# A change to a kernel

A Trainium2 kernel in Tile. Each change is traced through the code before it is run; then its result is given, and at the end why.

## The inputs

From the reference program:

~~~python
kernel_name = 'mk_macaron_d1_jaxref_r8_032874'
_drawn_inputs = setup_inputs
def setup_inputs(seed: int=0):
    np.random.seed(seed)
    _w = jnp.asarray
    def _L0_attn_setup():
        import jax, jax.numpy as jnp
        import numpy as np
        BATCH, SEQ, D_MODEL, N_HEADS, D_HEAD = (2, 256, 256, 16, 128)
        ATTN_SCALE = np.sqrt(D_HEAD).astype(np.float32)
        IGNORE = jnp.float32(-100000.0)
        key = jax.random.key(seed)
        ks = jax.random.split(key, 5)
        init = 1.0 / np.sqrt(D_MODEL)
        return {'x': jax.random.normal(ks[0], (BATCH, SEQ, D_MODEL), jnp.float32), 'W_Q': jax.random.normal(ks[1], (N_HEADS, D_MODEL, D_HEAD), jnp.float32) * init, 'W_K': jax.random.normal(ks[2], (N_HEADS, D_MODEL, D_HEAD), jnp.float32) * init, 'W_V': jax.random.normal(ks[3], (N_HEADS, D_MODEL, D_HEAD), jnp.float32) * init, 'W_O': jax.random.normal(ks[4], (N_HEADS, D_HEAD, D_MODEL), jnp.float32) * init, 'b_Q': jnp.zeros((N_HEADS, D_HEAD), jnp.float32), 'b_K': jnp.zeros((N_HEADS, D_HEAD), jnp.float32), 'b_V': jnp.zeros((N_HEADS, D_HEAD), jnp.float32), 'b_O': jnp.zeros((D_MODEL,), jnp.float32)}
    _L0_attn_in = _L0_attn_setup()
    def _L0_ffn_setup():
        import jax, jax.numpy as jnp
        import numpy as np
        H = 256
        E = 8
        TOP_K = 2
        I_MOE = 176
        I_SH = 704
        BS, NT = (2, 64)
        key = jax.random.key(seed)
        ks = jax.random.split(key, 7)
        s = lambda d: (1.0 / np.sqrt(d)).astype(np.float32)
        return {'hidden_states': jax.random.normal(ks[0], (BS, NT, H), jnp.float32), 'gate_w': jax.random.normal(ks[1], (E, H), jnp.float32) * s(H), 'w1': jax.random.normal(ks[2], (E, 2 * I_MOE, H), jnp.float32) * s(H), 'w2': jax.random.normal(ks[3], (E, H, I_MOE), jnp.float32) * s(I_MOE), 'shared_gate_up_w': jax.random.normal(ks[4], (2 * I_SH, H), jnp.float32) * s(H), 'shared_down_w': jax.random.normal(ks[5], (H, I_SH), jnp.float32) * s(I_SH), 'shared_gate_w': jax.random.normal(ks[6], (1, H), jnp.float32) * s(H)}
    _L0_ffn_in = _L0_ffn_setup()
    _d = {'L0_attn_x': _L0_attn_in['x'], 'L0_attn_W_Q': _L0_attn_in['W_Q'], 'L0_attn_W_K': _L0_attn_in['W_K'], 'L0_attn_W_V': _L0_attn_in['W_V'], 'L0_attn_W_O': _L0_attn_in['W_O'], 'L0_attn_b_Q': _L0_attn_in['b_Q'], 'L0_attn_b_K': _L0_attn_in['b_K'], 'L0_attn_b_V': _L0_attn_in['b_V'], 'L0_attn_b_O': _L0_attn_in['b_O'], 'L0_ffn_gate_w': _L0_ffn_in['gate_w'], 'L0_ffn_w1': _L0_ffn_in['w1'], 'L0_ffn_w2': _L0_ffn_in['w2'], 'L0_ffn_shared_gate_up_w': _L0_ffn_in['shared_gate_up_w'], 'L0_ffn_shared_down_w': _L0_ffn_in['shared_down_w'], 'L0_ffn_shared_gate_w': _L0_ffn_in['shared_gate_w']}
    _x0 = _d['L0_attn_x']
    _d['L0_attn_x'] = jax.random.normal(jax.random.fold_in(jax.random.key(seed), 1), (4, 256, 256), dtype=_x0.dtype)
    del _x0
    return _d
def setup_inputs(seed=0):
    import zlib
    import numpy as np
    out = dict(_drawn_inputs(seed))
    spreads = {'L0_attn_b_Q': (0.0, 0.1),
     'L0_attn_b_K': (0.0, 0.1),
     'L0_attn_b_V': (0.0, 0.1),
     'L0_attn_b_O': (0.0, 0.1)}
    factors = {}
    for name, (base, spread) in spreads.items():
        noise = np.random.default_rng([zlib.crc32(name.encode()), seed]).standard_normal(out[name].shape)
        drawn = base * np.exp(spread * noise) if base else spread * noise
        out[name] = jnp.asarray(drawn.astype(out[name].dtype))
    for name, factor in factors.items():
        out[name] = (out[name] * factor).astype(out[name].dtype)
    return out
~~~

## The kernel

This version passes the check below. Parts that the changes do not touch are left out, as marked.

~~~python
import math
from contextlib import ExitStack
import concourse.bass as bass
import concourse.tile as tile
from concourse import mybir
from concourse.masks import make_identity
from concourse._compat import with_exitstack
F32 = mybir.dt.float32
F32R = mybir.dt.float32r
BF16 = mybir.dt.bfloat16
I32 = mybir.dt.int32
AF = mybir.ActivationFunctionType
ALU = mybir.AluOpType
AX = mybir.AxisListType
P = 128
B, S, D = 4, 256, 256
H, DH = 16, 128
E, IM, ISH = 8, 176, 704
NT = B * S // P
TPB = 4
NB = NT // TPB
TB = TPB * P
DC = D // P
GU = 2 * IM
REST = IM - P
HALF = 64
NSC = ISH // P
# ... lines 28 to 39 stand in the diff
    ctx: ExitStack,
    tc: tile.TileContext,
    x,
    w_route,
    w_gu,
    w_down,
    w_sgu,
    w_sdown,
    w_heads,
# ... lines 49 to 52 left out
):
    nc = tc.nc
    const = ctx.enter_context(tc.tile_pool(name="const", bufs=1))
    work = ctx.enter_context(tc.tile_pool(name="work", bufs=2))
    small = ctx.enter_context(tc.tile_pool(name="small", bufs=1))
    psum = ctx.enter_context(tc.tile_pool(name="psum", bufs=2, space=bass.MemoryType.PSUM))
    dram = ctx.enter_context(tc.tile_pool(name="dram", bufs=1, space=bass.MemoryType.DRAM))
    def ps_a(name):
        return psum.tile([P, 512], F32, tag="a", name=name, bufs=4)
    def ps_b(name):
# ... lines 63 to 70 stand in the diff
        size = math.prod(shape)
        if dtype == BF16:
            size //= 2
        v = area[:, start : start + size]
        if dtype is not None:
            v = v.bitcast(dtype)
        if len(shape) == 2:
            v = v.rearrange("p (a b) -> p a b", b=shape[1])
        elif len(shape) == 3:
            v = v.rearrange("p (a b c) -> p a b c", b=shape[1], c=shape[2])
        return v
    W = DC * GH * DH
    m = {}
    def area(name, phase, size, dtype):
        return work.tile([P, size], dtype, tag=name, name=f"{name}_{phase}", bufs=1)
    def area_a(phase):
        t = area("area_a", phase, E * DC * GU, F32R)
# ... lines 88 to 95 left out
    def area_b(phase):
        t1 = area("area_b1", phase, 6 * TB, F32R)
        t2 = area("area_b2", phase, 5 * TB, F32 if phase == 2 else F32R)
        if phase != 2:
            m["hid"] = [carve((t1, t2)[i // 6], i % 6 * TB, [TB]) for i in range(11)]
            return
        m["wqk1"] = [[carve(t1, (q * 2 + i) * W, [DC, GH * DH]) for i in range(2)] for q in range(2)]
        m["z"].append([carve(t1, 4 * W + i * TB, [TB]) for i in range(2)])
        m["v"] = [carve(t2, 2 * b * TB, [TPB, GH * DH]) for b in range(2)]
        m["aT"] = [carve(t2, 4 * TB, [3 * P])]
    def area_c(phase):
        t1 = area("area_c1", phase, 2688, F32 if phase == 2 else F32R)
        t2 = area("area_c2", phase, 1536, F32)
        if phase == 2:
            m["q"] = [carve(t1, b * TB, [TB]) for b in range(2)]
            m["k"] = [carve(t1, (2 + b) * TB, [TB]) for b in range(2)]
            m["aT"].append(carve(t1, 4 * TB, [3 * P]))
            m["s"] = [carve(t2, b * 3 * P, [3, P]) for b in range(4)]
            return
# ... lines 115 to 122 stand in the diff
        m["at"] = carve(t2, 1024, [2, NT, E])
    xt = [keep(f"x{blk}", [P, TPB, D]) for blk in range(NB)]
    def load_x(blk, t0, t1):
        rows = slice((blk * TPB + t0) * P, (blk * TPB + t1) * P)
        nc.sync.dma_start(xt[blk][:, t0:t1, :], x[rows, :].rearrange("(t p) d -> p t d", p=P))
    cst = keep("cst", [P, sum(CONSTS.values())])
    part, at = {}, 0
    for name, size in CONSTS.items():
        part[name] = cst[:, at : at + size]
        at += size
    ident = part["ident"]
# ... lines 134 to 149 stand in the diff
    def router_weights():
        raw = staged("wr_raw", [P, DC, E + 1], w_route, nc.sync)
        split(raw, wr[0][:, :, : E + 1], wr[1][:, :, : E + 1])
    wsgu = [keep(f"wsgu{i}", [P, 11, DC, P], F32R) for i in range(2)]
    def sgu_weights(c):
        n = slice(c, min(c + 2, 11))
        raw = staged(f"sgu{c}", [P, n.stop - n.start, DC, P], w_sgu[:, n], nc.sync)
        split(raw, wsgu[0][:, n], wsgu[1][:, n])
    wsdown = [keep(f"wsdown{i}", [P, NSC + 1, D], F32R) for i in range(2)]
    def sdown_weights(c):
        n = slice(c, c + 2)
        raw = staged(f"sdown{c}", [P, 2, D], w_sdown[:, n], nc.sync)
        split(raw, wsdown[0][:, n], wsdown[1][:, n])
    one8 = keep("one8", [P, E])
    nc.gpsimd.memset(one8, 1.0)
    ones = keep("ones", [P, P], BF16)
    nc.gpsimd.memset(ones, 1.0)
    hid = [keep(f"hid{i}", [P, 2 * P]) for i in range(2)]
# ... lines 168 to 171 left out
    before = keep("before", [P, P], BF16)
    def gu_weights(n, e, lo_eng):
        raw = staged(f"w1_{n}_{e}", [P, DC * GU], w_gu[:, e, :], nc.sync)
        if n == 1:
            nc.scalar.copy(w1hi[:, e], raw)
        lo_eng.tensor_tensor(m["w1lo"][:, e], raw, w1hi[:, e], ALU.subtract)
    def down_weights(e, lo_eng):
        raw = staged(f"w2_{e}", [P, 2, D], w_down[e], nc.sync)
        split(raw, w2[0][:, e], w2[1][:, e], lo_eng)
    def passes(ps, ws, xs, start, stop):
        for i, (a, b) in enumerate(((0, 0), (0, 1), (1, 0))):
            nc.tensor.matmul(ps, ws[a], xs[b], start=start and i == 0, stop=stop and i == 2)
# ... lines 184 to 186 left out
    def stats(blk, n, tt):
        nm = f"{n}_{blk}"
        if tt == 0:
            mvs[blk] = small.tile([P, TPB, 2], F32, tag="mv", name=f"mv_{nm}", bufs=2)
        st = small.tile([P, 6], F32, tag="st", name=f"st_{nm}_{tt}", bufs=4)
        nc.vector.bn_stats(st, xt[blk][:, tt, :])
        return lambda: nc.vector.bn_aggr(mvs[blk][:, tt, :], st)
    def root(blk, n):
        rss[blk] = rs = small.tile([P, TPB], F32, tag="rs", name=f"rs_{n}_{blk}", bufs=2)
        nc.vector.tensor_scalar(rs, mvs[blk][:, :, 1], LN_EPS, None, ALU.add)
        nc.gpsimd.tensor_tensor(rs, rs, half, ALU.pow)
    def measure(blk, n):
        for f in [stats(blk, n, tt) for tt in range(TPB)]:
            f()
        root(blk, n)
    def norm(blk, n):
        xn[n, blk] = t = work.tile([P, TPB, D], F32, tag="xn", name=f"xn_{n}_{blk}", bufs=1)
        for tt in range(TPB):
            nc.vector.tensor_scalar(
                t[:, tt, :], xt[blk][:, tt, :], mvs[blk][:, tt, 0:1], rss[blk][:, tt : tt + 1],
                ALU.subtract, ALU.mult,
# ... lines 208 to 214 stand in the diff
        for dc in range(DC):
            for tt in range(TPB):
                nc.tensor.transpose(
                    pts[dc][:, tt * P : (tt + 1) * P], xn[n, blk][:, tt, dc * P : (dc + 1) * P], ident
                )
            nc.scalar.copy(xT[blk][0][:, dc, :], pts[dc])
            nc.vector.tensor_tensor(xT[blk][1][:, dc, :], pts[dc], xT[blk][0][:, dc, :], ALU.subtract)
    lg = {}
    lT = {}
    def stat(n, name, shape=(P, NT), dt=F32):
        return small.tile(list(shape), dt, tag=name, name=f"{name}_{n}")
    def logits(blk, n):
        pl = ps_b(f"pl_{n}_{blk}")
# ... lines 228 to 234 stand in the diff
        pt = ps_b(f"plt_{n}_{blk}")
        for tt in range(TPB):
            nc.tensor.transpose(
                pt[:, tt * 16 : tt * 16 + E + 1], lT[blk][: E + 1, tt * P : (tt + 1) * P],
                ident[: E + 1, : E + 1],
            )
        nc.vector.tensor_copy(
            lg[n][:, blk * TPB : (blk + 1) * TPB, :],
            pt[:, : TPB * 16].rearrange("p (t e) -> p t e", e=16)[:, :, : E + 1],
        )
    def route(n):
        lo = lg[n][:, :, :E]
        oh = stat(n, "oh", (P, 2, NT, E))
        gates = stat(n, "gates", (P, 3, NT))
        def spread(t):
            return t.unsqueeze(2).to_broadcast([P, NT, E])
        def first_max(src, k, oh_k):
            m = stat(n, f"m{k}")
            nc.vector.tensor_reduce(m, src, AX.X, ALU.max)
            eq = stat(n, "eq", (P, NT, E))
            nc.vector.tensor_tensor(eq, src, spread(m), ALU.is_equal)
            nc.vector.tensor_mul(eq, eq, rank)
            r = stat(n, "r")
            nc.vector.tensor_reduce(r, eq, AX.X, ALU.max)
# ... lines 259 to 264 stand in the diff
        both = stat(n, "both", (P, NT + 1, E), BF16)
        nc.vector.memset(both[:, NT, :], 0.0)
        nc.vector.tensor_tensor(both[:, :NT, :], oh[:, 0], oh[:, 1], ALU.add)
        nc.vector.tensor_sub(gates[:, 0, :], m1, m2)
        nc.vector.tensor_sub(gates[:, 1, :], m2, m1)
        nc.vector.tensor_copy(gates[:, 2, :], lg[n][:, :, E])
        nc.scalar.activation(gates, gates, AF.Tanh, scale=0.5)
        nc.vector.tensor_scalar(gates, gates, 0.25, 0.25, ALU.mult, ALU.add)
        yield gates, None, None
        pr = ps_b(f"pr_{n}")
        nc.tensor.matmul(
            pr[:, : (NT + 1) * E], before, both.rearrange("p t e -> p (t e)"), start=True, stop=False
        )
        for t in range(NT):
            nc.tensor.matmul(
                pr[:, (t + 1) * E : (NT + 1) * E].rearrange("p (t e) -> p t e", e=E),
                ones,
                both[:, t : t + 1, :].to_broadcast([P, NT - t, E]),
# ... lines 283 to 288 left out
        nc.vector.tensor_tensor(
            more, pr3[:, NT, :].unsqueeze(2).to_broadcast([P, E, NT]), thr, ALU.is_gt
        )
        nt_e = stat(n, "nt_e", (P, E))
        nc.vector.tensor_reduce(nt_e, more, AX.X, ALU.add)
        end = stat(n, "end", (P, E))
        nc.vector.tensor_tensor_scan(end, one8, nt_e, 0.0, ALU.mult, ALU.add)
        first = stat(n, "first", (P, E))
        nc.vector.tensor_sub(first, end, nt_e)
        nc.vector.scalar_tensor_tensor(
            rk, first.unsqueeze(1).to_broadcast([P, NT, E]), float(P), pr3[:, :NT, :],
            ALU.mult, ALU.add,
        )
        atk = m["at"]
        nc.vector.tensor_tensor(
            atk, oh, rk.unsqueeze(1).to_broadcast([P, 2, NT, E]), ALU.mult
        )
# ... lines 306 to 311 stand in the diff
        nc.vector.tensor_scalar(split_i[:, 1], slot_i, P - 1, None, ALU.bitwise_and)
# ... lines 313 to 321 stand in the diff
                place[:, ts].unsqueeze(2).to_broadcast([P, NT, P]),
                part["iota"].unsqueeze(1).to_broadcast([P, NT, P]),
                ALU.is_equal,
            )
        past = m["past"]
        nc.vector.tensor_tensor(
            past, parts[:, 0].unsqueeze(2).to_broadcast([P, 2 * NT, J]),
# ... lines 329 to 341 stand in the diff
            nc.tensor.matmul(
# ... lines 343 to 353 stand in the diff
            part["edge"][0:1].unsqueeze(2).to_broadcast([1, J, E]), ALU.is_le,
        )
        ex = stat(n, "ex", (1, J))
# ... lines 357 to 377 stand in the diff
        nc.scalar.copy(t[0], pt3)
        nc.vector.tensor_tensor(t[1], pt3, t[0], ALU.subtract)
    w1f = w1hi.rearrange("p e i -> p (e i)")
    w2f = [w.rearrange("p e c d -> p (e c d)") for w in w2]
    chosen = {}
    def expert_b(n, j, expert):
        if j % 4 == 0:
            n4 = min(4, SLOT_TILES - j)
            _, vals = nc.values_load_multi_w_load_instructions(
                expert[0:1, j : j + n4], engines=[mybir.EngineType.PE], min_val=0, max_val=E - 1,
                skip_runtime_bounds_check_because="a count of ones, cut at E - 1",
# ... lines 389 to 392 left out
        pg = ps_a(f"pg_{n}_{j}")
        for dc in range(DC):
# ... lines 395 to 403 left out
        nc.vector.tensor_mul(
            h[:, P:].rearrange("p (i r) -> p i r", i=2)[:, :, :REST],
            sl[:, P:].unsqueeze(1).to_broadcast([P, 2, REST]),
            pg[:, IM + P : GU].unsqueeze(1).to_broadcast([P, 2, REST]),
        )
    def expert_c(n, j):
        ph = ps_c(f"ph_{n}_{j}")
        for c in range(2):
            nc.tensor.transpose(
                ph[:, c * P : (c + 1) * P], hid[j % 2][:, c * P : (c + 1) * P], ident
            )
        t = m["hT"][j % 3]
        nc.scalar.copy(t.rearrange("p c t -> p (c t)"), ph[:, : 2 * P])
        nc.vector.tensor_tensor(m["hL"][j % 3], ph[:, :P], t[:, 0, :], ALU.subtract)
        nc.vector.tensor_tensor(t[HALF:, 1, :], ph[HALF:, P : 2 * P], t[HALF:, 1, :], ALU.subtract)
    def expert_d(n, j):
        e = chosen[j]
        py = ps_a(f"py_{n}_{j}")
        at = [bass.ds(e * (2 * D) + c * D, D) for c in range(2)]
        t = m["hT"][j % 3]
# ... lines 424 to 485 stand in the diff
        for i in range(2):
            nc.tensor.matmul(
                po[:, :D], m["hid"][0][:, cols], wsdown[i][:, NSC, :], start=i == 0, stop=False
            )
        for c in range(NSC):
            passes(
                po[:, :D], [t[:, cols] for t in m["hid"][2 * c + 1 : 2 * c + 3]],
                [w[:, c, :] for w in wsdown], False, c == NSC - 1,
            )
        xx = xt[blk][:, tt, :]
        t = blk * TPB + tt
        nc.vector.scalar_tensor_tensor(xx, po[:, :D], gates[:, 2, t : t + 1], xx, ALU.mult, ALU.add)
    bqkv = keep("bqkv", [P, 3, H])
    bq, bk, bv = (bqkv[:, i, :] for i in range(3))
    bo = keep("bo", [P, D])
    def biases():
        nc.sync.dma_start(bqkv, b_qkv)
        nc.sync.dma_start(bo, b_o.partition_broadcast(P))
# ... lines 504 to 512 stand in the diff
        h = g * GH + j
        w = m[f"wqk{g % 2}"]["qk".index(name)]
        pp = ps_a(f"p{name}_{blk}_{h}")
        for dc in range(DC):
            passes(
                pp, [t[:, dc, j * DH : (j + 1) * DH] for t in w], [t[:, dc, :] for t in xT[blk]],
                dc == 0, dc == DC - 1,
            )
        if name == "q":
            nc.scalar.activation(m["q"][i % 2], pp, AF.Identity, bias=bq[:, h : h + 1])
        else:
            nc.vector.tensor_scalar(m["k"][i % 2], pp, bk[:, h : h + 1], None, ALU.add)
    def values(i, b):
        g, blk, _ = units[i]
        pv = ps_a(f"pv_{blk}_{g}_{b}")
        for k in range(2):
            cols = slice((2 * b + k) * P, (2 * b + k + 1) * P)
# ... lines 530 to 538 left out
    def scores(i, b):
        o = b * S
        nm = f"{i}_{b}"
        q, k = m["q"][i % 2], m["k"][i % 2]
        ps = ps_b(f"ps_{nm}")
# ... lines 544 to 567 left out
    def turn_scores(i, b):
        pt = ps_c(f"pt_{i}_{b}")
# ... lines 570 to 577 left out
        g, blk, j = units[i]
# ... lines 579 to 590 left out
    def project_out(i, b):
        g, blk, _ = units[i]
# ... lines 593 to 600 left out
        xx = xt[blk][:, 2 * b : 2 * b + 2, :].rearrange("p t d -> p (t d)")
        nc.vector.tensor_add(xx, po, xx)
    def attention_step(i, extra=()):
        extra = dict(extra)
# ... lines 605 to 624 left out
                values(nxt, b)
        others(0)
        turn_scores(i, 0)
        turn_scores(i, 1)
        do(3)
        others(1)
        do(4)
        weigh(i)
# ... lines 633 to 660 stand in the diff
            "turn": lambda blk: turn(blk, n),
            "logits": lambda blk: logits(blk, n),
            "lturn": lambda blk: logits_turn(blk, n),
            "route": lambda _: routing(),
            "fetch": lambda _: first_fetches(),
            "a": lambda j: expert_a(n, j),
        }
        def planned(plan):
            return {
# ... lines 670 to 692 stand in the diff
        return plan
    def heads(g, *names):
        return [lambda n=n: load_head(g, n) for n in names]
    def splits(g, *names):
        return [lambda n=n: split_head(g, n) for n in names]
    for area_x in (area_a, area_b, area_c):
        area_x(1)
    load_x(0, 0, 2)
    load_x(0, 2, 4)
    measure(0, 1)
# ... lines 703 to 754 stand in the diff
    project(0, "k")
    values(0, 0)
    for tt in range(TPB):
        state1["come"](TPB + tt)
# ... lines 759 to 773 stand in the diff
                1: [(2, splits(g + 1, "k")), (5, heads(g + 1, "v"))],
                2: [(2, splits(g + 1, "v"))],
                3: [],
            }[r])
        if g > 0 and r == 0:
            also(extra, [(4, heads(g, "o"))])
        if g > 0 and r == 1:
            also(extra, [(1, splits(g, "o"))])
        if i == last:
            extra = {
# ... lines 784 to 830 stand in the diff
    from concourse.bass_utils import run_bass_kernel_spmd
    a = {n.removeprefix("L0_"): np.asarray(v) for n, v in inputs.items()}
    w1 = a["ffn_w1"].transpose(2, 0, 1)
    w1 = w1.reshape(DC, P, E, GU).transpose(1, 2, 0, 3)
    sgu = a["ffn_shared_gate_up_w"]
    g, u = sgu[:ISH], sgu[ISH:]
    n = NSC * P
    chunks = np.stack([g[:n].reshape(NSC, P, D), u[:n].reshape(NSC, P, D)], axis=1)
    sgu = np.concatenate([chunks.reshape(2 * n, D), g[n:], u[n:]], axis=0)
    sgu = sgu.reshape(2 * NSC + 1, P, DC, P).transpose(3, 0, 2, 1)
    route = np.concatenate([a["ffn_gate_w"], a["ffn_shared_gate_w"]], axis=0)
    w2 = a["ffn_w2"].transpose(0, 2, 1)
    rest = np.pad(w2[:, P:], ((0, 0), (0, HALF - REST), (0, 0)))
    down = np.stack([w2[:, :P], np.concatenate([rest, rest], axis=1)], axis=2)
    sdown = a["ffn_shared_down_w"].T
    sdown = np.concatenate([sdown, sdown[n:]], axis=0).reshape(NSC + 1, P, D).transpose(1, 0, 2)
    heads = [
# ... lines 848 to 851 left out
    heads = np.stack(heads, axis=1)
    arrays = {
        "x": a["attn_x"].reshape(B * S, D),
        "w_route": route.T.reshape(DC, P, E + 1).transpose(1, 0, 2),
        "w_gu": w1.reshape(P, E, DC * GU),
# ... lines 857 to 859 left out
        "w_heads": heads,
        "b_qkv": np.stack([a[f"attn_b_{n}"].T for n in "QKV"], axis=1),
        "b_o": a["attn_b_O"],
    }
    row = np.arange(P)
    consts = {
        "ident": np.eye(P),
        "before": row[:, None] < row[None, :],
        "iota": np.tile(row, (P, 1)),
        "mask": np.concatenate([NEG * (row[:, None] < row[None, :] - o) for o in (0, P, 0)], axis=1),
# ... lines 870 to 876 stand in the diff
    nc = bacc.Bacc("TRN2", target_bir_lowering=False, num_devices=1)
    args = [
        nc.dram_tensor(n, v.shape, mybir.dt.from_np(v.dtype), kind="ExternalInput").ap()
# ... lines 880 to 886 stand in the diff
~~~

## The check

Each version is built for the chip and then run in the instruction-level simulator with its race detector on. The run must end, and the outputs must be finite and agree with the reference within bounds. A version can fail by a data race, a semaphore race, a deadlock, NaN or inf, wrong values, a read of memory that it has not written, or a refusal by the build. The simulator fills memory that was never written with NaN and refuses most reads of bytes that still belong to an earlier tile. Tile gives a tile its slot at its first write; tiles of one tag take their slots in the order in which the code first writes them, while other ready work may be reordered; a deadlock over slots is found when the kernel is built.

## Change 1, to the kernel above

~~~diff
--- before.py
+++ after.py
@@ -28,12 +28,17 @@
 GH = 2
 NG = H // GH
 SLOT_TILES = 2 * NT + E - 1
+STEPS = 2 * (11 + TPB)
+SPAN = 2 * B * S
+XG = 6
+STAGES = 4
 NEG = -1.0e30
 LN_EPS = 1e-5
 SCALE = 1.0 / math.sqrt(DH)
 CONSTS = {
     "ident": P, "before": P, "iota": P, "mask": 3 * P, "rank": NT * E, "thr": E * NT,
-    "edge": SLOT_TILES, "tok": 2 * NT,
+    "edge": SLOT_TILES, "tok": 1 + 2 * NT,
+    "spare": SLOT_TILES,
 }
 @with_exitstack
 def tile_macaron(
@@ -63,8 +68,8 @@
         return psum.tile([P, 512], F32, tag="b", name=name)
     def ps_c(name):
         return psum.tile([P, 512], F32, tag="c", name=name)
-    normed = dram.tile([B * S, D], F32, name="normed")
-    results = dram.tile([SLOT_TILES * P, D], F32, name="results")
+    normed = dram.tile([B * S + 1, D], F32, name="normed")
+    results = dram.tile([1 + 2 * SPAN + SLOT_TILES * P, D], F32, name="results")
     def keep(name, shape, dtype=F32):
         return const.tile(list(shape), dtype, tag=name, name=name)
     def carve(area, start, shape, dtype=None):
@@ -115,8 +120,8 @@
         m["xgT"] = [[carve(t1, (b * 2 + i) * D, [DC, P]) for i in range(2)] for b in range(3)]
         m["hT"] = [carve(t1, 1536 + b * 384, [2, P]) for b in range(3)]
         m["hL"] = [carve(t1, 1536 + b * 384 + 256, [P]) for b in range(3)]
-        m["xg"] = [carve(t2, b * D, [D]) for b in range(4)]
-        m["y"] = [carve(t2, 1024 + b * D, [D]) for b in range(2)]
+        m["xg"] = [carve(t2, b * D, [D]) for b in range(XG)]
+        m["back"] = [carve(t2, b * 2 * D, [2, D]) for b in range(XG // 2)]
         J = SLOT_TILES
         m["past"] = carve(t2, 0, [2 * NT, J])
         m["here"] = carve(t2, 2 * NT * J, [2, 2 * NT, J], BF16)
@@ -134,16 +139,18 @@
     mask = part["mask"].rearrange("p (b k) -> p b k", k=P)
     rank = part["rank"].rearrange("p (t e) -> p t e", e=E)
     thr = part["thr"].rearrange("p (e j) -> p e j", e=E)
-    tok = part["tok"].rearrange("p (i t) -> p i t", i=2)
+    spare = part["spare"]
     def split(raw, hi, lo, lo_eng=None):
         nc.scalar.copy(hi, raw)
         (lo_eng or nc.vector).tensor_tensor(lo, raw, hi, ALU.subtract)
     def staged(name, shape, src, queue):
-        t = work.tile(shape, F32, tag="stage", name=name, bufs=3)
+        t = work.tile(shape, F32, tag="stage", name=name, bufs=STAGES)
         queue.dma_start(t, src)
         return t
     half = keep("half", [P, TPB])
     nc.gpsimd.memset(half, -0.5)
+    zero = keep("zero", [1, D])
+    nc.gpsimd.memset(zero, 0.0)
     wr = [keep(f"wr{i}", [P, DC, P], F32R) for i in range(2)]
     for i in range(2):
         nc.gpsimd.memset(wr[i].bitcast(F32), 0.0)
@@ -208,7 +215,7 @@
             )
         if n != 2:
             nc.sync.dma_start(
-                normed[blk * TB : (blk + 1) * TB, :].rearrange("(t p) d -> p t d", p=P), t
+                normed[1 + blk * TB : 1 + (blk + 1) * TB, :].rearrange("(t p) d -> p t d", p=P), t
             )
     def turn(blk, n):
         pts = [ps_b(f"lnp_{n}_{blk}_{dc}") for dc in range(DC)]
@@ -228,7 +235,7 @@
         for dc in range(DC):
             passes(pl, [w[:, dc, :] for w in wr], [t[:, dc, :] for t in xT[blk]], dc == 0, dc == DC - 1)
         lT[blk] = work.tile([P, TB], F32, tag="h", name=f"lT_{n}_{blk}")
-        nc.vector.tensor_copy(lT[blk][: E + 1, :], pl[: E + 1, :])
+        nc.scalar.copy(lT[blk][: E + 1, :], pl[: E + 1, :])
     def logits_turn(blk, n):
         if blk == 0:
             lg[n] = stat(n, "lg", (P, NT, E + 1))
@@ -259,6 +266,7 @@
             nc.vector.tensor_tensor(oh_k, eq, spread(r), ALU.is_equal)
             return m
         m1 = first_max(lo, 1, oh[:, 0])
+        yield gates, None, None
         rest = stat(n, "rest", (P, NT, E))
         nc.vector.scalar_tensor_tensor(rest, oh[:, 0], -3.0e38, lo, ALU.mult, ALU.add)
         m2 = first_max(rest, 2, oh[:, 1])
@@ -306,6 +314,7 @@
         slot_i = stat(n, "slot_i", (P, 2 * NT), I32)
         with nc.allow_low_precision("whole numbers below 4096"):
             nc.vector.tensor_reduce(slot_i, atk.rearrange("p k t e -> p (k t) e"), AX.X, ALU.add)
+        yield gates, None, None
         J = SLOT_TILES
         split_i = stat(n, "split_i", (P, 2, 2 * NT), I32)
         nc.vector.tensor_scalar(split_i[:, 0], slot_i, 7, None, ALU.logical_shift_right)
@@ -313,9 +322,10 @@
         parts = stat(n, "parts", (P, 2, 2 * NT))
         nc.vector.tensor_copy(parts, split_i)
         place = parts[:, 1]
-        yield gates, None, None
         lanes = work.tile([P, 2 * NT, P], BF16, tag="xn", name=f"lanes_{n}", bufs=1)
         for k in range(2):
+            if k:
+                yield gates, None, None
             ts = slice(k * NT, (k + 1) * NT)
             nc.vector.tensor_tensor(
                 lanes[:, ts, :],
@@ -329,13 +339,10 @@
             part["edge"].unsqueeze(1).to_broadcast([P, 2 * NT, J]), ALU.is_equal,
         )
         here = m["here"]
-        nc.vector.tensor_scalar(here[:, 0], past, tok[:, 0, 0:1], None, ALU.mult)
-        for k in range(2):
-            ts = slice(k * NT, (k + 1) * NT)
-            nc.vector.tensor_tensor(
-                here[:, 1, ts, :], past[:, ts], tok[:, 1, :].unsqueeze(2).to_broadcast([P, NT, J]),
-                ALU.mult,
-            )
+        nc.vector.tensor_scalar(here[:, 0], past, part["tok"][:, 0:1], None, ALU.mult)
+        nc.vector.tensor_tensor(
+            here[:, 1], past, part["tok"][:, 1:].unsqueeze(2).to_broadcast([P, 2 * NT, J]), ALU.mult
+        )
         yield gates, None, None
         pi = ps_b(f"pi_{n}")
         for t in range(2 * NT):
@@ -343,11 +350,20 @@
                 pi[:, : 2 * J].rearrange("p (i j) -> p i j", i=2),
                 lanes[:, t, :], here[:, :, t, :], start=t == 0, stop=t == 2 * NT - 1,
             )
-        token = stat(n, "token", (P, J), I32)
-        with nc.allow_low_precision("whole numbers below 1024"):
+        row = stat(n, "row", (P, J), I32)
+        with nc.allow_low_precision("whole numbers below 4096"):
             nc.vector.tensor_reduce(
-                token, pi[:, : 2 * J].rearrange("p (i j) -> p j i", i=2), AX.X, ALU.add
-            )
+                row, pi[:, : 2 * J].rearrange("p (i j) -> p j i", i=2), AX.X, ALU.add
+            )
+        source = stat(n, "source", (P, J), I32)
+        nc.vector.tensor_scalar(source, row, SPAN - 1, None, ALU.bitwise_and)
+        yield gates, None, source
+        rowf = stat(n, "rowf", (P, J))
+        nc.vector.tensor_copy(rowf, row)
+        alone = stat(n, "alone", (P, J))
+        nc.vector.scalar_tensor_tensor(alone, rowf, 0.0, spare, ALU.is_equal, ALU.mult)
+        target = stat(n, "target", (P, J), I32)
+        nc.vector.tensor_tensor(target, rowf, alone, ALU.add)
         done = stat(n, "done", (1, J, E))
         nc.vector.tensor_tensor(
             done, end[0:1].unsqueeze(1).to_broadcast([1, J, E]),
@@ -357,21 +373,21 @@
         nc.vector.tensor_reduce(ex, done, AX.X, ALU.add)
         expert = stat(n, "expert", (1, J), I32)
         nc.vector.tensor_scalar(expert, ex, float(E - 1), None, ALU.min)
-        yield gates, (expert, token), slot_i
-    def fetch(j, token):
+        yield gates, (expert, target), source
+    def fetch(j, source):
         nc.gpsimd.indirect_dma_start(
-            out=m["xg"][j % 4],
+            out=m["xg"][j % XG],
             out_offset=None,
             in_=normed[:, :],
-            in_offset=bass.IndirectOffsetOnAxis(ap=token[:, j : j + 1], axis=0),
-            bounds_check=B * S - 1,
+            in_offset=bass.IndirectOffsetOnAxis(ap=source[:, j : j + 1], axis=0),
+            bounds_check=B * S,
             oob_is_err=True,
         )
     def expert_a(n, j):
         pt = ps_b(f"pxg_{n}_{j}")
         for dc in range(DC):
             nc.tensor.transpose(
-                pt[:, dc * P : (dc + 1) * P], m["xg"][j % 4][:, dc * P : (dc + 1) * P], ident
+                pt[:, dc * P : (dc + 1) * P], m["xg"][j % XG][:, dc * P : (dc + 1) * P], ident
             )
         pt3 = pt[:, :D].rearrange("p (c t) -> p c t", c=DC)
         t = m["xgT"][j % 3]
@@ -424,62 +440,81 @@
         passes(py[:, :D], (t[:, 0, :], m["hL"][j % 3]), [w[:, at[0]] for w in w2f], True, False)
         for i in range(2):
             nc.tensor.matmul(py[:, :D], t[:, 1, :], w2f[i][:, at[1]], start=False, stop=i == 1)
-        nc.scalar.copy(m["y"][j % 2], py[:, :D])
-        nc.sync.dma_start(results[j * P : (j + 1) * P, :], m["y"][j % 2])
+        ys[j] = work.tile([P, D], F32, tag="stage", name=f"y_{n}_{j}", bufs=STAGES)
+        nc.scalar.copy(ys[j], py[:, :D])
+    ys = {}
+    sent = {}
+    def send(n, j, target):
+        sent[n, j] = s = nc.gpsimd.indirect_dma_start(
+            out=results[:, :],
+            out_offset=bass.IndirectOffsetOnAxis(ap=target[:, j : j + 1], axis=0),
+            in_=ys[j],
+            in_offset=None,
+            bounds_check=2 * SPAN + SLOT_TILES * P,
+            oob_is_err=True,
+        )
+        tc.declare_no_dep(s.ins, group=f"sent{n}", reason="the rows differ")
+        tc.add_to_no_dep_group(f"sent{n}", s.ins)
     back = {}
-    def fetch_back(t, n, slot):
-        for k in range(2):
-            if t < 2:
-                g = m["xg"][2 * t + k]
-            else:
-                g = work.tile([P, D], F32, tag="back", name=f"back_{n}_{t}_{k}", bufs=4)
-            back[t, k] = g
-            nc.gpsimd.indirect_dma_start(
-                out=g,
-                out_offset=None,
-                in_=results[:, :],
-                in_offset=bass.IndirectOffsetOnAxis(
-                    ap=slot[:, k * NT + t : k * NT + t + 1], axis=0
-                ),
-                bounds_check=SLOT_TILES * P - 1,
-                oob_is_err=True,
+    def fetch_back(t, n):
+        if t < XG // 2:
+            g = m["back"][t]
+        else:
+            g = work.tile([P, 2, D], F32, tag="stage", name=f"back_{n}_{t}", bufs=STAGES)
+        back[t] = g
+        rows = results[1 : 1 + 2 * SPAN, :].rearrange("(k r) d -> r k d", k=2)
+        load = nc.sync.dma_start(g, rows[t * P : (t + 1) * P])
+        for j in range(SLOT_TILES):
+            tc.add_manual_dep(
+                load.ins, sent[n, j].ins.name,
+                mybir.DependencyInfo(mybir.DependencyClass.Sync, mybir.DependencyReason.DATA),
+                reason="any tile may have a token's results",
             )
     def combine(t, gates):
         xx = xt[t // TPB][:, t % TPB, :]
         for k in range(2):
             nc.vector.scalar_tensor_tensor(
-                xx, back[t, k], gates[:, k, t : t + 1], xx, ALU.mult, ALU.add
-            )
+                xx, back[t][:, k, :], gates[:, k, t : t + 1], xx, ALU.mult, ALU.add
+            )
+    late = []
     def shared_up(blk, n):
         xs = xT[blk]
-        for i, c in enumerate((NSC, *range(NSC))):
-            nm = f"{n}_{blk}_{c}"
-            last = c == NSC
-            ps = []
-            for k in range(1 if last else 2):
-                p = ps_a(f"psh_{nm}_{k}")
-                for dc in range(DC):
-                    passes(
-                        p, [w[:, 2 * c + k, dc, :] for w in wsgu], [t[:, dc, :] for t in xs],
-                        dc == 0, dc == DC - 1,
-                    )
-                ps.append(p)
-                if k == 0 and not last:
-                    yield
-            h = work.tile([P, TB], F32, tag="h", name=f"h_{nm}")
-            hi = m["hid"][0 if last else 2 * c + 1]
-            if last:
-                up = slice(HALF, P)
-                nc.scalar.activation(h[up], ps[0][:HALF], AF.Silu)
-                nc.vector.tensor_mul(h[up], h[up], ps[0][up])
-                nc.vector.tensor_copy(hi[up], h[up])
-                nc.scalar.copy(hi[:HALF], hi[up])
-                nc.vector.tensor_tensor(hi[up], h[up], hi[up], ALU.subtract)
-            else:
-                nc.scalar.activation(h, ps[0], AF.Silu)
-                nc.vector.tensor_mul(h, h, ps[1])
-                split(h, hi, m["hid"][2 * c + 2])
+        def project_up(c, k):
+            p = ps_a(f"psh_{n}_{blk}_{c}_{k}")
+            for dc in range(DC):
+                passes(
+                    p, [w[:, 2 * c + k, dc, :] for w in wsgu], [t[:, dc, :] for t in xs],
+                    dc == 0, dc == DC - 1,
+                )
+            return p
+        def new_h(c):
+            return work.tile([P, TB], F32, tag="h", name=f"h_{n}_{blk}_{c}")
+        def finish_late():
+            while late:
+                late.pop()()
+        pg = project_up(NSC, 0)
+        yield
+        h, hi, up = new_h(NSC), m["hid"][0], slice(HALF, P)
+        nc.scalar.activation(h[up], pg[:HALF], AF.Silu)
+        nc.vector.tensor_mul(h[up], h[up], pg[up])
+        nc.vector.tensor_copy(hi[up], h[up])
+        nc.scalar.copy(hi[:HALF], hi[up])
+        late.append(lambda h=h, hi=hi: nc.vector.tensor_tensor(hi[up], h[up], hi[up], ALU.subtract))
+        for c in range(NSC):
+            pg = project_up(c, 0)
             yield
+            finish_late()
+            h = new_h(c)
+            nc.scalar.activation(h, pg, AF.Silu)
+            pu = project_up(c, 1)
+            yield
+            nc.vector.tensor_mul(h, h, pu)
+            hi, lo = m["hid"][2 * c + 1 : 2 * c + 3]
+            nc.scalar.copy(hi, h)
+            late.append(
+                lambda h=h, hi=hi, lo=lo: nc.vector.tensor_tensor(lo, h, hi, ALU.subtract)
+            )
+        finish_late()
     def shared_down(blk, n, tt, gates):
         cols = slice(tt * P, (tt + 1) * P)
         po = ps_c(f"pso_{n}_{blk}_{tt}")
@@ -504,9 +539,9 @@
     raws = {}
     def load_head(g, name):
         raws[name] = staged(f"w{name}_raw{g}", [P, 2, GH * DH], w_heads[g, "qkvo".index(name)], nc.sync)
-    def split_head(g, name):
+    def split_head(g, name, lo_eng=nc.gpsimd):
         w = {"q": m[f"wqk{g % 2}"][0], "k": m[f"wqk{g % 2}"][1], "v": m["wv"], "o": m["wo"]}[name]
-        split(raws[name], w[0], w[1], nc.gpsimd)
+        split(raws[name], w[0], w[1], lo_eng)
     units = [(g, blk, j) for g in range(NG) for blk in range(NB) for j in range(GH)]
     def project(i, name):
         g, blk, j = units[i]
@@ -633,28 +668,30 @@
         do(5)
     def add_bo(blk):
         nc.vector.tensor_add(xt[blk], xt[blk], bo.unsqueeze(1).to_broadcast([P, TPB, D]))
-    def up_then_down(blk, n, state):
-        yield from shared_up(blk, n)
-        for tt in range(TPB):
-            shared_down(blk, n, tt, state["gates"])
-            yield
+    def shared(n, state):
+        for blk in range(NB):
+            yield from shared_up(blk, n)
+            for tt in range(TPB):
+                shared_down(blk, n, tt, state["gates"])
+                yield
     def weave(main, steps, plan):
-        for i in range(steps):
-            if next(main, main) is main:
-                break
+        for i in steps:
+            next(main)
             for f in plan.get(i, ()):
                 f()
     def ffn(n, ahead, plan, tail_plan):
-        state = {}
+        state = state3 if n == 3 else {}
         def routing():
             if "steps" not in state:
                 state["steps"] = route(n)
-            state["gates"], tiles, state["slot"] = next(state["steps"])
+            state["gates"], tiles, source = next(state["steps"])
+            if source is not None:
+                state["source"] = source
             if tiles:
-                state["expert"], state["token"] = tiles
+                state["expert"], state["target"] = tiles
         def first_fetches():
-            for j in range(4):
-                fetch(j, state["token"])
+            for j in range(XG):
+                fetch(j, state["source"])
         act = {
             "measure": lambda blk: measure(blk, n),
             "norm": lambda blk: norm(blk, n),
@@ -670,23 +707,24 @@
                 k: [f if callable(f) else (lambda f=f: act[f[0]](f[1])) for f in fs]
                 for k, fs in plan.items()
             }
-        count = 11 + TPB
-        weave(up_then_down(0, n, state), count, planned(plan))
-        rest = up_then_down(1, n, state)
-        weave(rest, ahead, {k - count: v for k, v in planned(plan).items()})
+        main = shared(n, state)
+        weave(main, range(ahead), planned(plan))
         J = SLOT_TILES
-        for j in range(J + 2):
-            if j + 4 < J:
-                fetch(j + 4, state["token"])
+        for j in range(J + 3):
             if j < J:
                 expert_b(n, j, state["expert"])
             if 1 <= j <= J:
                 expert_c(n, j - 1)
             if j + 2 < J:
                 expert_a(n, j + 2)
-            if j >= 2:
+            if 2 <= j <= J + 1:
                 expert_d(n, j - 2)
-        weave(rest, count, tail_plan(state))
+            if j >= 3:
+                send(n, j - 3, state["target"])
+            if XG <= j + XG - 1 < J:
+                fetch(j + XG - 1, state["source"])
+        weave(main, range(STEPS - ahead), tail_plan(state))
+        next(main, None)
     def also(plan, more):
         for k, fs in more:
             plan.setdefault(k, []).extend(fs)
@@ -703,52 +741,55 @@
     nc.sync.dma_start(cst[:, :P], consts[:, :P])
     sgu_weights(10)
     router_weights()
-    norm(0, 1)
     sgu_weights(0)
     load_x(1, 0, 4)
     nc.sync.dma_start(cst[:, P:], consts[:, P:])
+    norm(0, 1)
     turn(0, 1)
+    measure(1, 1)
+    nc.sync.dma_start(normed[0:1, :], zero)
+    state1 = {}
+    state3 = {}
     def tail1(state):
-        gates, slot = state["gates"], state["slot"]
+        gates = state["gates"]
         def come(t):
             combine(t, gates)
             stats(t // TPB, 2, t % TPB)()
         state1.update(state, come=come)
         area_a(2)
-        for t in range(TPB):
-            fetch_back(t, 1, slot)
+        for t in range(NT):
+            fetch_back(t, 1)
+        for n in "qkvo":
+            load_head(0, n)
         return {
-            0: heads(0, "q", "k", "v"),
-            1: splits(0, "q"),
-            2: splits(0, "k"),
-            3: [lambda: come(0), *splits(0, "v"), *heads(0, "o")],
-            5: [lambda: come(1)],
-            6: splits(0, "o"),
-            7: [lambda: come(2)],
-            8: [lambda: come(3), lambda: root(0, 2)],
-            9: [lambda: [fetch_back(TPB + t, 1, slot) for t in range(TPB)], lambda: norm(0, 2)],
-            10: [lambda: turn(0, 2)],
+            1: [lambda: split_head(0, "q", nc.vector)],
+            2: [lambda: split_head(0, "k", nc.vector)],
+            3: [lambda: split_head(0, "v", nc.vector)],
+            4: [lambda: split_head(0, "o", nc.vector)],
+            5: [lambda: come(0)],
+            6: [lambda: come(1), lambda: come(2)],
+            7: [lambda: come(3), lambda: root(0, 2), lambda: norm(0, 2), lambda: turn(0, 2)],
         }
-    state1 = {}
     plan = {
-        0: [("measure", 1)],
-        1: [lambda: sgu_weights(2), ("norm", 1)],
-        2: [("turn", 1), ("logits", 0)],
+        0: [("norm", 1)],
+        1: [("turn", 1), lambda: sgu_weights(2)],
+        2: [("logits", 0)],
         3: [lambda: sgu_weights(4), ("lturn", 0)],
         4: [("logits", 1)],
-        5: [lambda: sgu_weights(6), ("lturn", 1)],
-        6: [("route", 0), lambda: nc.vector.tensor_copy(before, part["before"])],
-        7: [lambda: sgu_weights(8)],
-        8: [("route", 0), lambda: sdown_weights(4)],
-        9: [("route", 0), lambda: sdown_weights(0)],
-        10: [lambda: sdown_weights(2)],
+        5: [lambda: sgu_weights(6), ("lturn", 1), lambda: nc.vector.tensor_copy(before, part["before"])],
+        6: [("route", 0), lambda: sdown_weights(4)],
+        7: [("route", 0), lambda: sgu_weights(8)],
+        8: [("route", 0), lambda: sdown_weights(0)],
+        9: [("route", 0), lambda: sdown_weights(2)],
+        11: [("route", 0)],
         12: [("route", 0), ("fetch", 0), biases],
-        16: [("a", 0)],
-        17: [("a", 1)],
+        13: [("route", 0)],
+        20: [("a", 0)],
+        21: [("a", 1)],
     }
-    also(plan, [(3 + e, [lambda e=e: gu_weights(1, e, nc.gpsimd)]) for e in range(E)])
-    also(plan, [(8 + e, [lambda e=e: down_weights(e, nc.vector)]) for e in range(E)])
-    ffn(1, 3, plan, tail1)
+    also(plan, [(k, [lambda e=e: gu_weights(1, e, nc.gpsimd)]) for e, k in enumerate((2, 4, 10, 11, 12, 13, 14, 14))])
+    also(plan, [(k, [lambda e=e: down_weights(e, nc.gpsimd)]) for e, k in enumerate((11, 12, 13, 15, 16, 17, 18, 19))])
+    ffn(1, 22, plan, tail1)
     area_b(2)
     area_c(2)
     project(0, "q")
@@ -759,15 +800,13 @@
     root(1, 2)
     values(0, 1)
     last = len(units) - 1
-    attn_order = tc.manual_schedule(engines={mybir.EngineType.PE, mybir.EngineType.DVE, mybir.EngineType.Activation})
-    attn_order.__enter__()
     for i in range(last + 1):
         g, r = divmod(i, 4)
         extra = {}
         if i == 0:
-            extra = {1: [lambda: norm(1, 2)], 3: [lambda: turn(1, 2)], 5: [lambda: add_bo(0)]}
-        if i == 1:
-            extra = {5: [lambda: add_bo(1)]}
+            extra = {3: [lambda: norm(1, 2)], 5: [lambda: turn(1, 2)]}
+        if i in (3, 4):
+            extra = {5: [lambda: add_bo(i - 3)]}
         if g + 1 < NG:
             also(extra, {
                 0: [(2, heads(g + 1, "q", "k")), (5, splits(g + 1, "q"))],
@@ -784,47 +823,46 @@
                 2: [lambda: measure(0, 3)], 4: [lambda: norm(0, 3)], 5: [lambda: turn(0, 3)]
             }
         attention_step(i, extra)
-    attn_order.__exit__(None, None, None)
     for b in range(2):
         project_out(last - 1, b)
     for area_x in (area_a, area_b, area_c):
         area_x(3)
+    def write(t):
+        nc.sync.dma_start(out[t * P : (t + 1) * P, :], xt[t // TPB][:, t % TPB, :])
     def tail3(state):
-        gates, slot = state["gates"], state["slot"]
+        gates = state["gates"]
         def finish(t):
             combine(t, gates)
-            if t < TPB:
-                write(t)
+            write(t)
         for t in range(NT):
-            fetch_back(t, 3, slot)
+            fetch_back(t, 3)
         return {
-            3: [lambda: finish(0)],
-            5: [lambda: finish(1)],
-            6: [lambda: finish(2)],
+            5: [lambda: finish(0)],
+            6: [lambda: finish(1), lambda: finish(2)],
             7: [lambda: finish(3)],
-            8: [lambda: finish(4), lambda: write(4)],
-            9: [lambda: finish(5), lambda: write(5)],
-            10: [lambda: finish(6), lambda: write(6)],
-            11: [lambda: finish(7), lambda: write(7)],
         }
-    def write(t):
-        nc.sync.dma_start(out[t * P : (t + 1) * P, :], xt[t // TPB][:, t % TPB, :])
     plan = {
         0: [("measure", 1)],
         1: [("logits", 0)],
-        2: [("norm", 1)],
-        3: [("lturn", 0)],
-        4: [("turn", 1)],
+        2: [("norm", 1), ("lturn", 0)],
+        3: [("turn", 1)],
         5: [("logits", 1)],
         6: [("lturn", 1)],
         7: [("route", 0)],
+        8: [("route", 0)],
         9: [("route", 0)],
         10: [("route", 0)],
-        13: [("route", 0), ("fetch", 0)],
-        15: [("a", 0), ("a", 1)],
+        11: [("route", 0)],
+        12: [("route", 0), ("fetch", 0)],
+        13: [("route", 0)],
+        19: [("a", 0)],
+        20: [("a", 1)],
     }
-    also(plan, [(3 + e, [lambda e=e: gu_weights(3, e, nc.gpsimd)]) for e in range(E)])
-    ffn(3, 3, plan, tail3)
+    also(plan, [(4 + e, [lambda e=e: gu_weights(3, e, nc.gpsimd)]) for e in range(E)])
+    ffn(3, 22, plan, tail3)
+    for t in range(TPB, NT):
+        combine(t, state3["gates"])
+        write(t)
 def kernel(**inputs):
     import numpy as np
     import concourse.bacc as bacc
@@ -870,7 +908,11 @@
         "rank": np.tile(E - np.arange(E), (P, NT)),
         "thr": np.tile(P * np.arange(NT), (P, E)),
         "edge": np.tile(np.arange(SLOT_TILES), (P, 1)),
-        "tok": np.concatenate([row[:, None].repeat(NT, axis=1), np.tile(P * np.arange(NT), (P, 1))], axis=1),
+        "tok": np.concatenate(
+            [1 + row[:, None], np.tile(np.concatenate([P * np.arange(NT), SPAN + P * np.arange(NT)]), (P, 1))],
+            axis=1,
+        ),
+        "spare": 1 + 2 * SPAN + row[:, None] + P * np.arange(SLOT_TILES),
     }
     arrays["consts"] = np.concatenate([consts[n] for n in CONSTS], axis=1).astype(np.float32)
     arrays = {f"in_{n}": np.ascontiguousarray(v) for n, v in arrays.items()}
@@ -880,7 +922,7 @@
         for n, v in arrays.items()
     ]
     out = nc.dram_tensor("out", (B * S, D), F32, kind="ExternalOutput").ap()
-    with tile.TileContext(nc) as tc:
+    with tile.TileContext(nc) as tc, tc.manual_schedule(engines={mybir.EngineType.PE, mybir.EngineType.DVE, mybir.EngineType.Activation, mybir.EngineType.Pool}):
         tile_macaron(tc, *args, out)
     r = run_bass_kernel_spmd(nc, [arrays], core_ids=[0])
     return r.results[0]["out"].reshape(B, S, D)
~~~

### Trace

1. The hunks, in order.
   - Constants: `STEPS = 2 * (11 + TPB)` = 30, `SPAN` = 2048, `XG` = 6, `STAGES` = 4. `tok` shrinks to 1 + 16 columns and `spare` adds 23.
   - DRAM: `normed` gets a leading row. `results` grows to 1 + 4096 + 2944 = 7041 rows.
   - `area_c2`: `xg` has 6 parts, `y` is gone, and `back` has 3 parts of [2, D].
   - `staged` uses `bufs=STAGES`, up from 3. `zero` is new. `normed` writes shift by one row.
   - `logits` copies on ScalarE. `route` has more yields and computes `row`, `source`, `target`.
   - `fetch` reads by `source`. `expert_d` writes a `ys` tile of tag `stage`. `send` scatters. `fetch_back` becomes a plain load.
   - `shared_up` is reordered with a `late` list. `split_head` takes an engine. One generator covers both blocks, and `ahead` is 22.
   - Both plans, both tails and the attention extras are redrawn. Manual order now covers PE, DVE, Activation and Pool for the whole kernel.

2. Row coding. A first choice gives 1 + p + 128t, in 1..1024. A second choice gives 2048 + 1 + p + 128t, in 2049..3072. Are both parts exact in BF16? The first part is at most 128. The second is a multiple of 128 up to 2944 = 128 * 23, so it is exact. `SPAN - 1` = 2047 masks 3072 to 1024 and 2049 to 1. An empty lane gives 0, which reads `normed` row 0, filled by `nc.sync.dma_start(normed[0:1, :], zero)`. This closes.

3. Targets. An empty lane goes to 4097 + p + 128j, at most 4097 + 127 + 2816 = 7040, which equals `bounds_check=2 * SPAN + SLOT_TILES * P`. The load view starts at row 1 and splits 4096 rows into k = 2 and r = 2048. Tile t therefore reads rows 1 + 128t + p and 2049 + 128t + p, which are the scattered rows. Rows 1025..2048 are unused and unread.

4. `area_c2` holds 1536 floats. Six `xg` parts fill it, and so do three `back` parts of 512. `past` ends at 368, `here` at 736, and `at` spans 1024..1151. The six first fetches run after the sixth yield, when `pi` and `slot_i` are already written in code. These overlaps lie inside one tile, whose accesses are tracked.

5. Yields against calls. The yields are: after `m1`, after the gates, after `slot_i`, at k = 1, after `here`, with `source`, and with `expert`. That makes seven. Plan 1 calls route at 6, 7, 8, 9, 11, 12, 13, also seven. Plan 3 calls it at 7 through 13, seven again. `("fetch", 0)` stands after the sixth call, where `source` exists. Lines 283 to 288 are left out; the old code showed four yields for four calls, so none hides there. Gates are written by the second call, before step 11 runs the first `shared_down`.

6. Generator count. `shared_up` yields 1 + 2 * 5 = 11 times and the downs yield 4, so 15 per block and 30 in all. `range(22)` plus `range(8)` matches that. Tail index 0 is step 22, and tail indices 4 to 7 carry the block 1 downs.

7. Expert loop. At j = 1, `fetch(6)` overwrites `xg[0]`, read by `expert_a(0)` at plan step 20. At j = 17, `fetch(22)` overwrites `xg[4]`, last read for tile 16 at j = 14. `ys[j]` is written at trip j + 2 and sent at j + 3, so about two of the four stage slots are live. `send(22)` comes at j = 25, the last trip. This closes.

8. Ordering of sends and loads. The sends share a no-dependence group, since their rows differ. Each load names all 23 sends by `add_manual_dep` with class Sync. Whether the first argument is the waiting side is not settled by the printed lines, though the reason string reads that way.

9. `stage` slots in `tail1`. Four slots serve the tag. The code first writes, in order:
   - `for t in range(NT): fetch_back(t, 1)`. With `if t < XG // 2`, t = 0, 1, 2 use `m["back"]`, and t = 3, 4, 5, 6, 7 take stage tiles. That is five.
   - `for n in "qkvo": load_head(0, n)`. That is four more, through `staged`.
   
   Once the last `ys` are released, back3, back4, back5 and back6 take the four slots. What releases each?
   - back3 is read by `come(3)`, at tail index 7.
   - back4 to back7 are read by `state1["come"](TPB + tt)`, which stands after `ffn(1, ...)`, `project(0, "q")`, `project(0, "k")` and `values(0, 0)`.
   
   The ninth tile in that order is raw o. The sixth is raw q, which needs a second release.

10. Can that second release come before raw q is needed? back7 takes back3's slot after `come(3)`. Raw q takes back4's slot after `come(4)`. Raw q is read at tail index 1 by `split_head(0, "q", nc.vector)`: a ScalarE copy, then a DVE subtract. DVE is under `manual_schedule`, so its order is the code's. The subtract stands ahead of `come(3)` (index 7), and further ahead of `come(4)`. The cycle is: DVE subtract of q waits for ScalarE's copy of q, which waits for the load of raw q, which waits for the slot of back4. That slot waits for `come(4)` on DVE, behind the subtract.

11. Could the q load take a slot before the back tiles? The four head loads come after the five backs in code, and tiles of one tag are first written in that order. So no. Even back7 alone stalls, since it needs `come(3)`, which sits behind the q subtract on DVE. Independently of DVE order, `project(0, "q")` reads `m["wqk0"][0]` on PE, written from raw q, and its evacuation stands ahead of `come(4)` in the code.

12. Does releasing `m["back"]` tiles help? `come(0)` to `come(2)` read `area_c2`, a different tag. They free nothing in `stage`. No other release lies between.

13. `tail3`. The stage tiles are back3 to back7 again, with nothing loaded after them. back7 waits for `finish(3)` at index 7, whose inputs do not depend on back7, and `combine(7)` comes after the loop. This is sound.

14. Operand legality. `lT` by `nc.scalar.copy` reads PSUM and writes SBUF, which ScalarE may do. The `zero` memset on GpSimd is in SBUF. The Pool subtracts in `down_weights` have SBUF operands, and the Trainium skill bars GpSimd only from PSUM. `STAGES` adds one slot of 704 floats, 2816 bytes, while the whole total cannot be formed.

15. Weighing. Row coding, bounds, yields and expert buffers hold. The direction of the manual dependence is only an open point. The stage queue of five back tiles ahead of four head loads over four slots is a cycle on any schedule that keeps the tag order and the DVE order. Slot cycles are met while building, ahead of any run-time effect. The forecast is a deadlock.

Verdict before the run: it deadlocks (chance of passing: 5 in 100).

### Result

The version deadlocked.

~~~text
DeadlockException: Deadlock detected!
Tile back_1_7_1565 (needed by I-1566, InstDMACopy from kernel.py::466) is waiting for a slot of tag 'stage' of pool 'work' (bufs=4); all of that tag's slots are held by back_1_3_1557, back_1_4_1559, back_1_5_1561, back_1_6_1563.
If the tiles on a line above must be live at the same time, raise bufs= for their tag or give some of them another tag.
  line 925, in kernel: with tile.TileContext(nc) as tc, tc.manual_schedule(engines={mybir.EngineType.PE, mybir.EngineType.DVE, mybir.EngineType.Activation, mybir.EngineType.Pool}):
~~~

## Trying a fix

Steps 9 to 12 found this: `back_1_3_1557` to `back_1_6_1563` hold all four `stage` slots, and `back_1_7_1565` waits ahead of the four head loads. The head weights, read first by `split_head`, must be loaded first; `come(3)` can then free a slot for back 7.

~~~diff
--- before.py
+++ after.py
@@ -758,8 +758,8 @@
         state1.update(state, come=come)
         area_a(2)
+        for n in "qkvo":
+            load_head(0, n)
         for t in range(NT):
             fetch_back(t, 1)
-        for n in "qkvo":
-            load_head(0, n)
         return {
             1: [lambda: split_head(0, "q", nc.vector)],
~~~

Raw q, k, v and o fill the four slots, and the splits at tail indices 1 to 4 free them for back 3 to 6. `come(3)` at index 7 frees one for back 7, before `come(4)` to `come(7)`. The order of `tail3` needs no change. No space is added. The remaining risk is a race hidden behind the build failure, in the scattered sends or their manual dependences; a pass is more likely than not. Chance of passing: 66 in 100.

The patched version passed the check.

The run confirms that head loads first in tag order let phase 1 build, and that the unchanged `tail3` works as the forecast held; the patched version was not run on a chip. The patch cures the fault and keeps all of the change's parts. It gives up one overlap: back 3 to 6 can no longer load before the head weights are split. The message names two other ways, a larger `bufs` for the tag or another tag for some of the tiles; neither was tried here.

## Why change 1 failed

The deciding rule is the first-write order of a tag, as stated for this check, together with the Vector order that `manual_schedule` keeps. Before the change, fetched results used `xg` parts and a tag of their own, `back`, with four slots. The `stage` tag then held raw weights alone, and `heads(0, "o")` came after the first two splits, so no result awaiting its `combine` could hold up a head load.

On a chip. The build stops while the instructions are being ordered, so no program exists and nothing reaches a chip.

The trace in hindsight. The forecast was right, by the real cause. Steps 9 and 10 decided it, with the sentence of step 11 on back7 alone.

Step 11 is false in "Independently of DVE order": `come(4)` reads no result of `project(0, "q")`.

Step 1 is false in "`tok` shrinks to 1 + 16 columns": the diff takes it from `2 * NT` = 16 to `1 + 2 * NT` = 17, so it grows by one. This has no part in the deadlock.

The direction of `add_manual_dep`, left open in step 8, was not tested by the failing build. The patched version keeps those calls and passed, which bears out the trace's reading. It also bears out step 13 on `tail3`, which it leaves unchanged. Step 5 leaned partly on left-out lines.

To carry over. When loads move ahead of their readers in one pool tag under a manual engine order, list the tag's first writes in code order. For each tile past `bufs`, check that the release it needs neither is queued behind nor depends on work that reads that tile or a later one of the tag.
